# A change to a kernel

A Trainium2 kernel in raw Bass. Each change is traced through the code before it is run; then its result is given, and at the end why.

## The inputs

From the reference program:

~~~python
kernel_name = 'mk_gnn_resnorm_d4_gnn_r8_c5eed4'
~~~

The reference program's inputs, by name, type and shape:

~~~text
x: float32 [6250, 256]
src: int32 [100000]
dst: int32 [100000]
edge_attr_3: float32 [100000, 3]
edge_type_16: int32 [100000]
edge_type_20: int32 [100000]
edge_type_32: int32 [100000]
edge_weight1: float32 [100000, 1]
L0_gnn_bases: float32 [8, 256, 256]
L0_gnn_w_comp: float32 [32, 8]
L1_gnn_weight: float32 [16, 256, 256]
L1_gnn_gate_weight: float32 [16, 256, 1]
L2_gnn_W: float32 [256, 256]
L2_gnn_a_src: float32 [8, 32]
L2_gnn_a_dst: float32 [8, 32]
L2_gnn_edge_W: float32 [256, 3]
L2_gnn_edge_b: float32 [256]
L2_gnn_bias: float32 [256]
L3_gnn_weight: float32 [20, 256, 256]
~~~

## The kernel

This version passes the check below. Parts that the changes do not touch are left out, as marked.

~~~python
from contextlib import ExitStack
import concourse.bass as bass
from concourse import mybir
F32 = mybir.dt.float32
F32R = mybir.dt.float32r
I32 = mybir.dt.int32
U8 = mybir.dt.uint8
BF16 = mybir.dt.bfloat16
ALU = mybir.AluOpType
ACT = mybir.ActivationFunctionType
AX = mybir.AxisListType
P = 128
D = 256
# ... lines 14 to 18 left out
R0, R1, R3 = 32, 16, 20
# ... lines 20 to 27 left out
def build(nc, x, edges, dst_last, bases, w_compT, w1, gate1T, w2, w2T, a_src, a_dst, edge_wT,
# ... lines 29 to 31 left out
    NW1 = -(-N // P)
    TILES = edges.shape[0]
    STEPS = TILES + NW1 - 1
    SLOT = -(-STEPS // NW1)
# ... lines 36 to 46 left out
    LEAD = 2 * EDGES
    TURN = -(-(TILES - LEAD) // NW1)
    COL = PAIRS - EDGES
    assert PAIRS + INNER == STEPS and EDGES % 8 == 0 and LEAD + TURN * NW1 >= TILES and SLOT * NW1 >= TILES + NW1 + 1
    assert all(m + k * (TILES - m) // NW1 <= min(TILES, LEAD + TURN * k) for m in range(EDGES + 1) for k in range(1, NW1 + 1))
    assert NWIN % 2 == 0 and KP + G <= KC * P and KP % QS == 0 and QM % BLK == 0 and KP < 256 * 4 and STEPS <= KP <= SLOT * NW1 and NW1 < 64
# ... lines 53 to 58 left out
    table3 = nc.dram_tensor("table3", (NW1 * P, R3 * D), F32).ap()
# ... lines 60 to 64 left out
    x1_dram = nc.dram_tensor("x1_dram", (NW1 * P, D), F32).ap()
    x2_dram = nc.dram_tensor("x2_dram", (NW1 * P, D), F32).ap()
    with ExitStack() as ctx:
# ... lines 68 to 135 left out
        assert BASES * 2 * OS == P and R0 * D + SLOTS * 512 <= 2 * NSC and 4 * BW + SLOTS * 512 <= 2 * NSC and R0 * D + 1024 <= NWIN * D
        assert 2 * CC == 512 and OQ == 8
# ... lines 138 to 148 left out
        WS = 2 * R3 * D
        S_BANKS = R3 * D // 512
# ... lines 151 to 160 left out
        s_xt_high_of, s_xt_low_of = (work_r[:, at:at + 512].rearrange("p (u c n) -> p u c n", u=2, c=2) for at in (128, 640))
# ... lines 162 to 167 left out
        W_STEP = [3 + 3 * b for b in range(S_BANKS)]
        assert 0 < EARLY < S_BANKS and W_STEP[-1] < 2 * SLOT
        assert WS + WS // 4 <= 2 * NSC + 16 - HW_ and HW_ <= 3 * KP // 4 and 4 * CH * HEADS <= 128
        assert KP % CH == 0 and BLK == CH and WS + WS // 4 <= 2 * NSC and S_BANKS % 2 == 0
# ... lines 172 to 182 left out
        f_unit = [A[:, WF + v * 2048:WF + (v + 1) * 2048] for v in range(2)]
        f_raw = [A[:, WF + 4096:WF + 4096 + 1024].rearrange("p (c n) -> p c n", c=2), targets1[:, :].rearrange("p (c n) -> p c n", c=2)]
        f_xin = onehot[:, 0:4, :].rearrange("p (u c) e -> p u (c e)", u=2)
        f_xs = onehot[:, 4:8, :].rearrange("p (u c) e -> p u (c e)", u=2)
        e_marks = A[:, 0:G * P].rearrange("p (s e) -> p s e", e=P)
        w2nat = work[:, 0:512].rearrange("p (c a) -> p c a", c=2)
        xb = A[:, 1536:2048].rearrange("p (u c) -> p u c", u=2)
        gat_stage = A[:, 2048:2048 + 2 * W2C].rearrange("p (u c) -> p u c", u=2)
        bias_row = work[:, 1568:1568 + D]
        part, rest = targets1[0:96, 0:HROW // 2].bitcast(BF16), targets1[0:96, HROW // 2:HROW // 2 + HROW]
# ... lines 193 to 201 stand in the diff
        alphaT = W[:, 0:NSC]
        keyT = XF[:, 8:8 + NSC]
        key_copies = [XF[:, 16 + NSC + u * 512:16 + NSC + (u + 1) * 512] for u in range(2)]
        maxT = W[:, NSC:2 * NSC]
        penalty = XF[:, 7:8 + NSC]
        prefix = A[:, NSC + 8:2 * NSC + 8]
        span = KC * P
        scratch = R0 * D + 1024
        dl_i = XF[0:NW1, scratch:scratch + TILES].bitcast(I32)
        dl_f = XF[0:NW1, scratch + 784:scratch + 784 + TILES]
# ... lines 212 to 217 left out
        recf, parts, rows32, rows16 = ([flat_ring[:, at + u * n:at + (u + 1) * n] for u in range(2)]
                                       for at, n in ((1344, 5 * P), (2624, 9 * P // 2), (3776, P), (4032, P // 2)))
# ... lines 220 to 222 left out
        assert TILES <= 784 and scratch + 1568 + 2 * span <= NWIN * D and scratch + 3 * FIELDS * P <= NWIN * D and KP <= 832 and 4032 + P <= U * GROW
# ... lines 224 to 238 left out
        assert span + P <= 1024 and 1024 + 4 * PAIRS + EDGES <= 1568 and PAIRS <= P and EDGES <= 64
# ... lines 240 to 263 left out
        L_TURNS = [(k, w, q) for k in range(NSB) for w in range(blocks_of(k)) for q in range(OQ)]
        L_AT = {turn: t for t, turn in enumerate(L_TURNS)}
# ... lines 266 to 270 left out
        assert NSB >= C0 + 2 * KC + 2 and all(L_AT[k, 0, 0] == 16 * k for k in range(C0 + 2 * KC + 2))
        def items_before(t):
            return sum(at < t for at in U_ITEMS)
# ... lines 274 to 277 left out
        W_AT = {step: n for n, step in enumerate(W_STEPS)}
        W_TICK = [[W_AT[step] for step in (("pair", g), ("inner", g - EDGES)) if step in W_AT] for g in range(TILES)]
        assert len(W_STEPS) == STEPS
# ... lines 281 to 283 left out
        def steps_by(p):
            return sum(len(w) for w in W_TICK[0:LEAD + TURN * (p + 1)])
        class Walk:
            def __init__(self, name, rounds, rels, tcol, table_, held):
                self.rounds, self.rels, self.tcol, self.table = rounds, rels, tcol, table_
                self.held = held.rearrange("p (s c) -> p s c", c=D)
                self.onehot_ready, self.step_done, self.added = (sem(f"{name}_{n}") for n in ("onehot_ready", "step_done", "added"))
# ... lines 291 to 297 left out
        f_x_in, f_x_out, f_raw_in, f_unit_free = ([sem(f"f_{n}{u}") for u in range(2)] for n in ("x_in", "x_out", "raw_in", "unit_free"))
        (f_w_high, f_w_low, f_ln, f_var, f_std, f_normed, f_turned, f_xt_high, f_xt_ready, f_gate_full, f_gate_ready, f_bank_full,
# ... lines 300 to 303 left out
        walk3 = Walk("s3", 2, R3, 2, table3.rearrange("n c -> (n c)"), W[:, G * P:G * P + EDGES * D])
        assert EDGES * D <= WF + 4096 and G * P + EDGES * D <= 2 * NSC and NR == 16
# ... lines 306 to 321 left out
        s_w_high, s_w_low, s_xt_high, s_xt_ready, s_bank_full, s_bank_free = (
# ... lines 323 to 330 left out
        def run(eng, parts):
            for n, (name, what) in enumerate(PHASES):
# ... lines 333 to 338 left out
        def table_place(t, s):
            _, w, q = L_TURNS[t]
# ... lines 341 to 345 left out
        def _(sp):
# ... lines 347 to 349 left out
            def layer0_transfers(_):
                rows = table.rearrange("(w p) (t c) -> w t p c", p=P, t=2)
                x_rows = x.rearrange("(k w p) c -> k p w c", p=P, w=2)
                def load_x(k):
                    if k >= 2:
                        sp.wait_ge(l_turned, k - 1)
                    sp.dma_start(l_x[k % 2], x_rows[k]).then_inc(l_x_in[k % 2], 16)
# ... lines 357 to 373 left out
                load_x(0)
                for i in range(P // OS):
                    sp.dma_start(comb_row[i * OS:(i + 1) * OS, :], w_compT[i % BASES].partition_broadcast(OS)).then_inc(u_coef, 16)
                load_x(1)
                sp.dma_start(dl_i, dst_last.partition_broadcast(NW1)).then_inc(u_last, 16)
                for k in range(NSB):
                    if k + 2 < NSB:
                        load_x(k + 2)
# ... lines 382 to 410 left out
            def fused_transfers(_):
                tab = walk1.table.rearrange("(w p c) -> w p c", p=P, c=R1 * D)
                x_rows = x.rearrange("(w p) c -> w p c", p=P)
                x1_rows = x1_dram.rearrange("(w p) c -> w p c", p=P)
                at = {}
                def place_of(k):
                    _, (reg,) = nc.values_load_multi_w_load_instructions(
                        order[0:1, k:k + 1], engines=[sp.engine], min_val=0, max_val=NW1 - 1,
                        skip_runtime_bounds_check_because="the order is a permutation of the windows")
                    at[k] = reg
                def load_x(k):
                    place_of(k)
                    sp.dma_start(f_xin[:, k % 2, :], x_rows[bass.ds(at[k], 1)].squeeze(0)).then_inc(f_x_in[k % 2], 16)
                def store_unit(q, v):
                    sp.wait_ge(f_bank_free, 8 * q + 4 * v + 4)
                    sp.dma_start(tab[bass.ds(at[q], 1), :, v * 2048:(v + 1) * 2048].squeeze(0), f_unit[v]).then_inc(f_unit_free[v], 16)
                sp.dma_start(gate_w[:, :, :], gate1T.rearrange("(c p) r -> p c r", p=P)).then_inc(f_gate_in, 16)
                sp.dma_start(walk_dst[:, 0:STEPS], dloc[:, 0:STEPS]).then_inc(v_kept, 16)
                for b in range(8):
                    if b == 2:
                        load_x(0)
                        load_x(1)
                    if b >= 2:
                        sp.wait_ge(f_w_low, b - 1)
                    for c in range(2):
# ... lines 436 to 451 stand in the diff
                sp.wait_ge(f_x_out[0], 16 * ((NW1 + 1) // 2))
                sp.wait_ge(f_x_out[1], 16 * (NW1 // 2))
            def gat_transfers(wk):
                x1_rows = x1_dram.rearrange("(w p) c -> w p c", p=P)
                x2_rows = x2_dram.rearrange("(w p) c -> w p c", p=P)
                at = {}
                def load_x(k):
                    _, (reg,) = nc.values_load_multi_w_load_instructions(
                        order[0:1, k:k + 1], engines=[sp.engine], min_val=0, max_val=NW1 - 1,
                        skip_runtime_bounds_check_because="the order is a permutation of the windows")
                    at[k] = reg
                    g = NW1 + k
                    sp.dma_start(f_xin[:, g % 2, :], x1_rows[bass.ds(at[k], 1)].squeeze(0)).then_inc(f_x_in[g % 2], 16)
                head_loads()
                load_x(0)
                load_x(1)
                for k in range(NW1):
                    g = NW1 + k
                    sp.wait_ge(g_biased, k + 1)
                    sp.dma_start(x2_rows[bass.ds(at[k], 1)].squeeze(0), xb[:, g % 2, :]).then_inc(f_x_out[g % 2], 16)
                    if k + 2 < NW1:
                        load_x(k + 2)
# ... lines 474 to 476 left out
                    sp.dma_start(gat_rows[bass.ds(at[k], 1)].squeeze(0), gat_stage[:, k % 2, 0:GROW]).then_inc(g_stored[k % 2], 16)
                for u in range(2):
                    sp.wait_ge(g_stored[u], 16 * ((NW1 + 1 - u) // 2))
                    sp.wait_ge(f_x_out[u], 16 * NW1)
            def spill(_):
# ... lines 482 to 484 left out
                def attributes(i, h):
                    for j in range(3):
                        sp.dma_start(attrT[32 * j:32 * j + 9, h % 2, :].rearrange("c (k e) -> c k e", e=P),
                                     attr_dram[bass.ds(i * RU + h * G, G)].rearrange("k c e -> c k e")).then_inc(a_attr[h % 2], 16)
                    sp.dma_start(place[:, h % 2, :], place_dram[bass.ds(i * RH + h, 1)].squeeze(0).partition_broadcast(P)).then_inc(a_attr[h % 2], 16)
                attributes(0, 0)
                with sp.Fori(0, RITERS) as i:
                    for h in range(RH):
# ... lines 493 to 495 left out
                        sp.dma_start(rows_dram[bass.ds(i * RH + h, 1)].squeeze(0).rearrange("p (s c) -> p s c", c=GROW),
# ... lines 497 to 506 left out
            def keep_ex(_):
# ... lines 508 to 510 left out
                for b in range(0, S_BANKS, 2):
# ... lines 512 to 517 left out
                sp.wait_ge(s_raw_early, 16 * (S_BANKS // 2 + 1))
            def sum_transfers(_):
# ... lines 520 to 522 left out
                at = {}
                def load_x(k):
                    _, (reg,) = nc.values_load_multi_w_load_instructions(
                        order[0:1, k:k + 1], engines=[sp.engine], min_val=0, max_val=NW1 - 1,
                        skip_runtime_bounds_check_because="the order is a permutation of the windows")
                    at[k] = reg
                    g = 2 * NW1 + k
                    sp.dma_start(f_xin[:, g % 2, :], x2_rows[bass.ds(at[k], 1)].squeeze(0)).then_inc(f_x_in[g % 2], 16)
# ... lines 531 to 535 left out
                    sp.dma_start(s_ex[:, c % 4], ex_dram[:, c % QB, c // QB, :].rearrange("p (k h) -> p k h", h=HEADS)
                                 ).then_inc(s_ex_in[c % 4], 16)
                    if c >= 4:
                        load_rows_of(c)
                def store_unit(q, v):
                    sp.wait_ge(s_bank_free, S_BANKS * q + S_BANKS // 2 * (v + 1))
                    sp.dma_start(tab[bass.ds(at[q], 1), :, v * WS // 4:(v + 1) * WS // 4].squeeze(0), s_unit[v]).then_inc(s_unit_free[v], 16)
                for c in range(4):
                    load_rows(c)
                load_weights(1, EARLY, S_BANKS, s_raw_late)
# ... lines 546 to 552 stand in the diff
                        if s % CH == 0 and 4 <= c < CHUNKS:
                            load_rows(c)
                        if j == 10 and 0 <= p < NW1:
                            g = 2 * NW1 + p
                            sp.wait_ge(f_normed, g + 1)
# ... lines 558 to 568 stand in the diff
                for u in range(2):
                    sp.wait_ge(s_unit_free[u], 16 * NW1)
                    sp.wait_ge(f_x_out[u], 16 * ((3 * NW1 + 1 - u) // 2))
            def last_stores(wk):
                x3_rows = x3_dram.rearrange("(w p) c -> w p c", p=P)
                full = out[0:(NW1 - 1) * P, :].rearrange("(w p) c -> p w c", p=P)
                at = {}
                def load_x(k):
                    _, (reg,) = nc.values_load_multi_w_load_instructions(
                        order[0:1, k:k + 1], engines=[sp.engine], min_val=0, max_val=NW1 - 1,
                        skip_runtime_bounds_check_because="the order is a permutation of the windows")
                    at[k] = reg
                    g = 3 * NW1 + k
                    sp.dma_start(f_xin[:, g % 2, :], x3_rows[bass.ds(at[k], 1)].squeeze(0)).then_inc(f_x_in[g % 2], 16)
                load_x(0)
                load_x(1)
                for p in range(NW1):
                    sp.wait_ge(f_normed, 3 * NW1 + p + 1)
                    sp.dma_start(out[bass.ds(at[p] * P, ROWS), :], last_acc[0:ROWS, bass.ds(at[p], 1), :].squeeze(1)).then_inc(stored, 16)
                    if p + 2 < NW1:
                        load_x(p + 2)
# ... lines 590 to 594 left out
        def _(pool):
            def layer0_records(_):
# ... lines 597 to 608 left out
                for c in range(2 * KC):
# ... lines 610 to 612 left out
                    pool.indirect_dma_start(out=rec[c % 3].rearrange("p f e -> p (f e)").bitcast(I32), out_offset=None,
                                            in_=edges.rearrange("t f e -> t (f e)"),
                                            in_offset=bass.IndirectOffsetOnAxis(ap=tile[:, c % KC:c % KC + 1], axis=0)).then_inc(u_rec[c % 3], 16)
            def fused_gathers(wk):
# ... lines 617 to 619 left out
                for e in range(EDGES):
                    if e >= NR:
                        pool.wait_ge(got[e % NR], wk.edge_arrived(e - NR))
                    pool.indirect_dma_start(out=wk.held[:, e, :], out_offset=None, in_=src,
                                            in_offset=bass.IndirectOffsetOnAxis(ap=idx[:, e:e + 1], axis=0)).then_inc(got[e % NR], 16)
                for m in range(INNER):
# ... lines 626 to 629 left out
                    pool.indirect_dma_start(out=f_ring[:, m % NR, :], out_offset=None, in_=src,
                                            in_offset=bass.IndirectOffsetOnAxis(ap=idx[:, EDGES + m:EDGES + m + 1], axis=0)).then_inc(got[m % NR], 16)
            def scores(_):
                with pool.Fori(0, RITERS) as i:
                    for h, place_ in enumerate(score_rows):
# ... lines 635 to 637 left out
                        for j in range(G):
                            pool.indirect_dma_start(out=place_[:, j, :], out_offset=None, in_=gat_table,
                                                    in_offset=bass.IndirectOffsetOnAxis(ap=ix[:, h, j:j + 1], axis=0)
                                                    ).then_inc(got_half[h], 16)
            def clear(_):
                pool.wait_ge(m_below, 1)
                pool.memset(XF[:, 0:NW1 * GROW], 0.0)
            def weigh(_):
# ... lines 646 to 663 left out
        def _(dve):
# ... lines 665 to 821 left out
            def records_of_steps(c, j):
# ... lines 823 to 830 left out
                if j in (6, 8, 12):
                    if j == 6 and c >= 2:
                        dve.wait_ge(u_attr, 64 * (c - 1))
                    ch(dve.tensor_copy(parts_[:, (6, 8, 12).index(j)], attrs))
                if j in (7, 11):
                    ch(dve.tensor_tensor(attrs, attrs, parts_[:, (7, 11).index(j)], ALU.subtract))
# ... lines 837 to 854 left out
            def layer0(_):
# ... lines 856 to 891 left out
                for t, (k, w, q) in enumerate(L_TURNS):
# ... lines 893 to 904 left out
            def register_of(table_, k, most):
                _, (reg,) = nc.values_load_multi_w_load_instructions(
# ... lines 907 to 909 left out
            def row_norm(wk, stage_, p, j, acc_):
                g = stage_ * NW1 + p
                h = f_xin[:, g % 2, :]
                if j == 1 and acc_ is not None:
                    at = register_of(order, p, NW1 - 1)
                    dve.wait_ge(f_x_in[g % 2], 16 * (g // 2 + 1))
                    dve.wait_ge(wk.added, steps_by(p))
                    dve.scalar_tensor_tensor(h, acc_[:, bass.ds(at, 1), :].squeeze(1), 0.0, h, ALU.max, ALU.add).then_inc(f_ln, 1)
                if j == 2:
                    dve.wait_ge(f_ln, 3 * g + 1)
                    dve.bn_stats(row6[:, g % 2, :], h).then_inc(f_ln, 1)
# ... lines 921 to 927 stand in the diff
                if g >= 2:
                    dve.wait_ge(f_x_out[g % 2], 16 * (g // 2))
                    dve.wait_ge(f_turned, g - 1)
                dve.wait_ge(f_ln, 3 * g + 3)
                dve.tensor_scalar(f_xs[:, g % 2, :], f_xin[:, g % 2, :], moments[:, g % 2, 0:1], moments[:, g % 2, 3:4],
                                  ALU.subtract, ALU.mult).then_inc(f_normed, 1)
            def fused_steps(wk, acc_, marks_, banks, rows, dst):
                def mark(n):
                    c = column(n)
                    return dve.tensor_scalar(marks_[:, n % G, :], iota[:, :], dst[:, c:c + 1], norm[:, c:c + 1], ALU.is_equal,
                                             ALU.mult).then_inc(wk.onehot_ready, 1)
                def add(n):
# ... lines 940 to 947 left out
                    a = acc_[:, bass.ds(window, 1), :].squeeze(1)
# ... lines 949 to 955 left out
                for k in range(NW1 + 1):
                    for j in range(TURN):
                        g = LEAD + k * TURN + j
# ... lines 959 to 962 left out
            def fused(wk):
# ... lines 964 to 973 left out
                    dve.wait_ge(f_turned, p + 1)
                    dve.tensor_copy(xt_high[:, p % 2, :, :], turned(p)).then_inc(f_xt_high, 1)
                def xt_low_part(p):
                    dve.wait_ge(f_xt_high, p + 1)
                    dve.tensor_tensor(xt_low[:, p % 2, :, :], turned(p), xt_high[:, p % 2, :, :].bitcast(F32), ALU.subtract).then_inc(f_xt_ready, 1)
                def rows(k, j):
                    p = k - 1
                    if (k, j) in F_LOWS:
                        low(F_LOWS.index((k, j)))
# ... lines 983 to 993 stand in the diff
            def gat(wk):
                dve.scalar_tensor_tensor(idx[:, 0:TILES], srcf[:, 0:TILES], float(wk.rels), types[:, wk.tcol, 0:TILES], ALU.mult, ALU.add).then_inc(v_idx, 1)
                ch(dve.memset(small[:, :], 0.0))
                ch(dve.memset(enc_w[:, :], 0.0))
                dve.sem_inc(z_zero, 1)
                ch(dve.memset(X[:, :, :], 0.0))
                def bias_part(p):
                    g = NW1 + p
                    dve.wait_ge(f_normed, g + 1)
                    dve.wait_ge(f_x_out[g % 2], 16 * (g // 2))
                    dve.tensor_tensor(xb[:, g % 2, :], f_xs[:, g % 2, :], bias_row, ALU.add).then_inc(g_biased, 1)
# ... lines 1005 to 1009 left out
                def rows(k, j):
# ... lines 1011 to 1016 left out
                    if j == 7:
                        normalise_row(NW1 + p)
# ... lines 1019 to 1024 left out
            def last(wk):
                dve.wait_ge(v_walk, 16)
                ch(dve.memset(A[:, 0:NWIN * D], 0.0))
                def rows(k, j):
# ... lines 1029 to 1033 left out
                    if j == 7:
                        at = register_of(order, p, NW1 - 1)
                        dve.wait_ge(f_ln, 3 * g + 3)
                        dve.tensor_scalar(last_acc[:, bass.ds(at, 1), :].squeeze(1), f_xin[:, g % 2, :], moments[:, g % 2, 0:1], moments[:, g % 2, 3:4],
                                          ALU.subtract, ALU.mult).then_inc(f_normed, 1)
                fused_steps(wk, last_acc, last_marks, SB1, rows, srcf)
                dve.wait_ge(f_normed, 4 * NW1)
# ... lines 1041 to 1054 left out
            def scores(_):
# ... lines 1056 to 1089 left out
                with dve.Fori(0, RITERS) as i:
                    for h in range(RH):
# ... lines 1092 to 1111 left out
                        dve.tensor_tensor(alpha[:, bass.ds(i * RU + h * G, G), :], S[:, :, :],
                                          score_rows[h][:, :, 0:HEADS], ALU.add).then_inc(a_alpha, 1)
                        dve.wait_ge(a_alpha, i * RH + (h + 2))
                        dve.tensor_copy(ix[:, h, :], idx[:, bass.ds(i * RU + (h * G + RU), G)]).then_inc(gs_ready, 1)
                dve.wait_ge(gs_ready, RH * RITERS + RH)
            def softmax(_):
# ... lines 1118 to 1188 left out
            def attention_sum(_):
# ... lines 1190 to 1192 left out
                def low(b):
                    bank = slice(b * 512, (b + 1) * 512)
                    dve.wait_ge(s_w_high, b + 1)
                    dve.tensor_tensor(s_low[:, :, bank], s_raw[:, :, bank], s_high[:, :, bank].bitcast(F32), ALU.subtract).then_inc(s_w_low, 1)
                def residual(p, j):
# ... lines 1198 to 1200 left out
                    heads_of = f_xs[:, g % 2, :].rearrange("p (h d) -> p h d", d=HD)
                    if j == 0:
                        dve.wait_ge(s_added, min(STEPS, SLOT * (p + 1)))
                        window_of[0] = register_of(order, p, NW1 - 1)
                        dve.tensor_scalar(inverse, s_acc[:, bass.ds(window_of[0], 1), 0:HEADS].squeeze(1), 1e-10, None, ALU.max).then_inc(s_ln, 1)
# ... lines 1206 to 1208 left out
                    if j == 2:
                        dve.wait_ge(s_ln, 3 * p + 2)
                        if g >= 2:
                            dve.wait_ge(f_x_out[g % 2], 16 * (g // 2))
                            dve.wait_ge(f_turned, g - 1)
                        dve.tensor_tensor(heads_of, s_acc[:, bass.ds(window_of[0], 1), HEADS:GROW].squeeze(1).rearrange("p (h d) -> p h d", d=HD),
                                          inverse.unsqueeze(2).to_broadcast([P, HEADS, HD]), ALU.mult).then_inc(s_ln, 1)
                    if j == 3:
                        dve.wait_ge(s_ln, 3 * p + 3)
                        dve.wait_ge(f_x_in[g % 2], 16 * (g // 2 + 1))
                        dve.tensor_tensor(h, h, f_xs[:, g % 2, :], ALU.add).then_inc(f_ln, 1)
                def turned(p):
                    return ps[:, SB, 0:D].rearrange("p (c n) -> p c n", c=2)
                def xt_high_part(p):
                    if p >= 2:
                        dve.wait_ge(s_bank_full, S_BANKS * (p - 1))
# ... lines 1225 to 1234 left out
                for k in range(NW1 + 1):
                    p = k - 1
                    for j in range(SLOT):
                        s = k * SLOT + j
                        if s < STEPS:
# ... lines 1240 to 1242 left out
                            dve.wait_ge(s_done, s + 1)
                            if s:
                                dve.wait_ge(s_added, s)
                            a = s_acc[:, bass.ds(window, 1), :].squeeze(1)
                            dve.tensor_tensor(a, a, ps[:, s % SB, 0:GROW], ALU.add).then_inc(s_added, 1)
                            window = window_next
                            if s % CH == CH - 1 and c + 2 < CHUNKS:
                                mark(c + 2)
                        if s in W_STEP:
                            low(W_STEP.index(s))
# ... lines 1253 to 1263 stand in the diff
                      "scores": scores, "softmax": softmax, "sum": attention_sum})
        @block.scalar
        def _(act):
            def layer0_copies(_):
                act.wait_ge(c_made, 1)
                act.activation(comb_high, comb_raw, ACT.Copy).then_inc(c_high, 1)
                act.wait_ge(loaded, seen[0])
                for c in range(2):
                    for h in range(2):
                        for s in range(2):
# ... lines 1274 to 1295 left out
                for t, (k, w, q) in enumerate(L_TURNS):
# ... lines 1297 to 1304 left out
            def fused_copies(wk):
# ... lines 1306 to 1309 left out
                def gates_of(q):
                    act.wait_ge(f_gate_full, q + 1)
                    act.activation(gate[:, q % 2, :], ps[:, SB, D:D + R1], ACT.Sigmoid).then_inc(f_gate_ready, 1)
                def evacuate_bank(q, b):
                    v = b // 4
                    if b % 4 == 0 and q >= 1:
                        act.wait_ge(f_unit_free[v], 16 * q)
                    if b == 0:
                        act.wait_ge(f_gate_ready, q + 1)
                    act.wait_ge(f_bank_full, 8 * q + b + 1)
                    bank = ps[:, SB + 1 + b % 4, :]
                    for i in range(2):
                        ins = act.activation(f_unit[v][:, (b % 4) * 512 + i * D:(b % 4) * 512 + (i + 1) * D], bank[:, i * D:(i + 1) * D],
# ... lines 1323 to 1338 stand in the diff
                    deviation(3 * NW1 + p)
            def gat_copies(wk):
                for p in range(NW1):
                    _, (at,) = nc.values_load_multi_w_load_instructions(
                        order[0:1, p:p + 1], engines=[act.engine], min_val=0, max_val=NW1 - 1,
                        skip_runtime_bounds_check_because="the order is a permutation of the windows")
                    deviation(NW1 + p)
                    act.wait_ge(g_out, p + 1)
                    if p >= 2:
                        act.wait_ge(g_stored[p % 2], 16 * (p // 2))
                    bank = ps[:, SB1 + 1 + p % 2, :]
                    row = hbuf[:, bass.ds(at, 1), :].squeeze(1).rearrange("p (h d) -> p h d", d=HD + 1)
# ... lines 1351 to 1354 left out
            def scores(_):
# ... lines 1356 to 1367 left out
            def softmax(_):
# ... lines 1369 to 1376 left out
            def sum_copies(_):
# ... lines 1378 to 1390 left out
                        act.wait_ge(s_raw_late, 16)
                    act.activation(s_high[:, :, bank], s_raw[:, :, bank], ACT.Copy).then_inc(s_w_high, 1)
                def evacuate_bank(q, b):
                    v, n = b // (S_BANKS // 2), b % (S_BANKS // 2)
                    if n == 0 and q >= 1:
                        act.wait_ge(s_unit_free[v], 16 * q)
                    act.wait_ge(s_bank_full, S_BANKS * q + b + 1)
                    act.activation(s_unit[v][:, n * 512:(n + 1) * 512], ps[:, SB + 1 + (S_BANKS * q + b) % SBANKS, :], ACT.Copy).then_inc(s_bank_free, 1)
                for c in range(2):
                    exps(c)
# ... lines 1401 to 1407 stand in the diff
                            exps(s // CH + 2)
                        if s % 2 == 1 and 3 <= s // 2 + 3 < HALVES:
# ... lines 1410 to 1421 stand in the diff
        @block.tensor
        def _(pe):
            def setup_item(t, n):
                early = len(U_EARLY)
                half = span // 2
                if n == 0:
                    pe.wait_ge(u_keys, 1)
                    for u, diag in enumerate((diag_key, diag_inner, diag_count, diag_new)):
                        ins = pe.matmul(ps[0:NW1, 0, u * 64:u * 64 + NW1], ones_rows[:, 0:NW1], diag, start=True, stop=True)
                if n in (1, 2):
# ... lines 1432 to 1445 left out
                if early <= n < early + 2 * KC:
                    c, late = (n - early) // 2, (n - early) % 2
                    if late == 0:
# ... lines 1449 to 1463 left out
            def layer0_products(_):
# ... lines 1465 to 1474 left out
                def base_products(k, q):
# ... lines 1476 to 1481 left out
                    for h in range(2):
                        for n, (w, rows, c) in enumerate(terms):
# ... lines 1484 to 1486 left out
                def combine(t):
# ... lines 1488 to 1496 left out
                    for h in range(2):
                        for n, (rows, c) in enumerate(terms):
# ... lines 1499 to 1510 left out
                for t, (k, w, q) in enumerate(L_TURNS):
# ... lines 1512 to 1522 left out
            def steps(wk, g, marks_, banks, entries):
                for n in W_TICK[g]:
                    kind, m = W_STEPS[n]
                    if kind == "pair" and m % 8 == 0:
                        _, entries[:] = nc.values_load_multi_w_load_instructions(
                            order[0:1, 64 + m:64 + m + 8], engines=[pe.engine], min_val=0, max_val=EDGES - 1,
                            skip_runtime_bounds_check_because="a pair's entry counts the tiles of the list's head, at most all of them")
                    pe.wait_ge(wk.onehot_ready, n + 1)
                    if kind == "pair":
                        if m < EDGES:
                            pe.wait_ge(got[m % NR], wk.edge_arrived(m))
                        rows = wk.held[:, bass.ds(entries[m % 8], 1), :].squeeze(1)
# ... lines 1535 to 1540 left out
            def fused_products(wk):
                def turn_row(p):
                    if p >= 1:
                        pe.wait_ge(f_gate_ready, p)
                    pe.wait_ge(f_normed, p + 1)
                    for c in range(2):
                        ins = pe.transpose(ps[:, SB, c * P:(c + 1) * P], f_xs[:, p % 2, c * P:(c + 1) * P], ident[:, :])
                    ins.then_inc(f_turned, 1)
                def gate_products(q):
                    pe.wait_ge(f_xt_ready, q + 1)
                    for n in range(4):
                        ins = pe.matmul(ps[:, SB, D:D + R1], (xt_high, xt_low)[n // 2][:, q % 2, n % 2, :].bitcast(F32), gate_w[:, n % 2, :],
                                        start=(n == 0), stop=(n == 3))
                    ins.then_inc(f_gate_full, 1)
                def bank_products(q, b):
                    m = 8 * q + b
                    if m >= 4:
                        pe.wait_ge(f_bank_free, m - 3)
                    terms = [(xt_high, f_high, c) for c in range(2)] + [(xt_high, f_low, c) for c in range(2)] + [(xt_low, f_high, c) for c in range(2)]
                    for n, (rows, w, c) in enumerate(terms):
                        ins = pe.matmul(ps[:, SB + 1 + b % 4, :], rows[:, q % 2, c, :], w[:, c, b * 512:(b + 1) * 512],
                                        start=(n == 0), stop=(n == len(terms) - 1))
                    ins.then_inc(f_bank_full, 1)
                entries = []
# ... lines 1565 to 1583 stand in the diff
                    steps(wk, g, last_marks, SB1, entries)
            def gat_products(wk):
                def head_vectors():
                    pe.wait_ge(g_loaded, head_count[0])
                    for c in range(2):
                        for k in range(2):
                            ins = pe.matmul(ps[:, 7, 16 * c:16 * c + 16], w2nat[:, k, c * P:(c + 1) * P], small[:, 16 * k:16 * k + 16],
                                            start=(k == 0), stop=(k == 1))
                        ins.then_inc(z_ps, 1)
                def turn_row(p):
                    g = NW1 + p
                    if p >= 1:
                        pe.wait_ge(g_xt, p)
                    pe.wait_ge(f_normed, g + 1)
                    for c in range(2):
                        ins = pe.transpose(ps[:, SB1, c * P:(c + 1) * P], f_xs[:, g % 2, c * P:(c + 1) * P], ident[:, :])
                    ins.then_inc(f_turned, 1)
# ... lines 1601 to 1613 left out
                for k in range(NW1 + 1):
                    p = k - 1
                    for j in range(TURN):
                        g = LEAD + k * TURN + j
# ... lines 1618 to 1621 left out
                        if p >= 0 and j == 9:
                            turn_row(p)
                        if p >= 0 and j == 13:
                            out_row(p)
            def scores(_):
# ... lines 1627 to 1636 left out
                with pe.Fori(0, RITERS) as i:
                    for h in range(RH):
                        _, regs = nc.values_load_multi_w_load_instructions(
                            win[0:1, bass.ds(i * RU + h * G, G)], engines=[pe.engine], min_val=0, max_val=NWIN - 1,
                            skip_runtime_bounds_check_because="a step's window counts windows that have begun, at most all of them")
                        pe.wait_ge(a_attr[h % 2], i * (64 * RH // 2) + (h // 2 * 64 + 64))
                        for q in range(4):
# ... lines 1644 to 1652 left out
                            for k in range(2):
                                j = 2 * q + k
                                ins = pe.matmul(ps[:, 4 + 2 * e + k, 0:HROW], targets[h % 2][:, j, :], hbuf[:, bass.ds(regs[j], 1), :].squeeze(1),
                                                start=True, stop=True)
                            ins.then_inc(a_hd, 1)
            def softmax(_):
# ... lines 1659 to 1684 left out
            def sum_products(_):
# ... lines 1686 to 1698 left out
                def turn_row(p):
                    g = 2 * NW1 + p
                    if p >= 1:
                        pe.wait_ge(s_xt_ready, p)
                    pe.wait_ge(f_normed, g + 1)
                    for c in range(2):
                        ins = pe.transpose(ps[:, SB, c * P:(c + 1) * P], f_xs[:, g % 2, c * P:(c + 1) * P], ident[:, :])
                    ins.then_inc(f_turned, 1)
                def bank_products(q, b):
                    m = S_BANKS * q + b
                    if m >= SBANKS:
                        pe.wait_ge(s_bank_free, m - SBANKS + 1)
                    terms = [(s_xt_high_of, s_high, c) for c in range(2)] + [(s_xt_high_of, s_low, c) for c in range(2)] + [(s_xt_low_of, s_high, c) for c in range(2)]
                    for n, (rows, w, c) in enumerate(terms):
                        ins = pe.matmul(ps[:, SB + 1 + m % SBANKS, :], rows[:, q % 2, c, :], w[:, c, b * 512:(b + 1) * 512],
# ... lines 1714 to 1733 stand in the diff
    import numpy as np
    import concourse.bacc as bacc
    from concourse.bass_utils import run_bass_kernel_spmd
    v = {k: np.asarray(a) for k, a in inputs.items()}
    E, N = v["dst"].shape[0], v["x"].shape[0]
    tiles = -(-E // P)
    pad = tiles * P - E
    def edge_rows(a, fill=0):
        return np.pad(np.ascontiguousarray(a), (0, pad), constant_values=fill).view(np.int32).reshape(tiles, 1, P)
    attr = v["edge_attr_3"]
# ... lines 1744 to 1762 left out
~~~

## The check

Each version is built for the chip and then run in the instruction-level simulator with its race detector on. The run must end, and the outputs must be finite and agree with the reference within bounds. A version can fail by a data race, a semaphore race, a deadlock, NaN or inf, wrong values, a read of memory that it has not written, or a refusal by the build. The simulator fills memory that was never written with NaN and refuses most reads of bytes that still belong to an earlier tile.

## Change 1, to the kernel above

~~~diff
--- before.py
+++ after.py
@@ -193,9 +193,11 @@
         src_kept = A[:, 5000:5000 + KP]
         SB1 = 4
         F_LOWS = [(0, 1), (0, 3), (0, 6), (0, 9), (0, 12), (1, 4), (1, 8), (1, 10)]
-        F_TICKS = (1, 2, 4, 6, 8, 9, 11, 13)
-        assert TURN == 14
-        BANK_TICKS = [1 + b * 15 // (R3 * D // 512) for b in range(R3 * D // 512)]
+        F_TICKS = [11 + b * TURN // 8 for b in range(8)]
+        S_TICKS = [11 + b * SLOT // S_BANKS for b in range(S_BANKS)]
+        assert TURN == 14 and SLOT == 17
+        def banks_at(ticks, turn, k, j, late=0):
+            return [(k - 1 - (t + late) // turn, b) for b, t in enumerate(ticks) if (t + late) % turn == j and 0 <= k - 1 - (t + late) // turn < NW1]
         assert 2048 + 2 * W2C <= 5000 and 1024 + 2 * W2C <= 1568
         assert 8 * 512 == R1 * D and WF + 6 * 2 * D + G * P <= 2 * NSC and WF + 4096 + 1024 <= 2 * NSC + 16
         assert NSC + 1280 + 4 * HROW <= 2 * NSC - U * GROW
@@ -436,16 +438,16 @@
                         sp.dma_start(f_raw[b % 2][:, c, :].rearrange("p (r o) -> p r o", o=D),
                                      w1[2 * b:2 * b + 2, c * P:(c + 1) * P, :].rearrange("r p o -> p r o")).then_inc(f_raw_in[b % 2], 16)
                 for k in range(1, NW1 + 2):
-                    p, q = k - 1, k - 2
-                    if q >= 0:
-                        store_unit(q, 0)
-                    if p < NW1:
-                        sp.wait_ge(f_normed, p + 1)
-                        sp.dma_start(x1_rows[bass.ds(at[p], 1)].squeeze(0), f_xs[:, p % 2, :]).then_inc(f_x_out[p % 2], 16)
-                        if p + 2 < NW1:
-                            load_x(p + 2)
-                    if q >= 0:
-                        store_unit(q, 1)
+                    p = k - 1
+                    for j in range(TURN):
+                        if p < NW1 and j == 7:
+                            sp.wait_ge(f_normed, p + 1)
+                            sp.dma_start(x1_rows[bass.ds(at[p], 1)].squeeze(0), f_xs[:, p % 2, :]).then_inc(f_x_out[p % 2], 16)
+                            if p + 2 < NW1:
+                                load_x(p + 2)
+                        for v in range(2):
+                            for q, _ in banks_at([F_TICKS[4 * v + 3]], TURN, k, j, 2):
+                                store_unit(q, v)
                 for v in range(2):
                     sp.wait_ge(f_unit_free[v], 16 * NW1)
                 sp.wait_ge(v_kept, 16)
@@ -546,7 +548,7 @@
                 load_x(0)
                 load_x(1)
                 for k in range(NW1 + 2):
-                    p, q = k - 1, k - 2
+                    p = k - 1
                     for j in range(SLOT):
                         s = k * SLOT + j
                         c = s // CH + 3
@@ -558,11 +560,9 @@
                             sp.dma_start(x3_rows[bass.ds(at[p], 1)].squeeze(0), f_xs[:, g % 2, :]).then_inc(f_x_out[g % 2], 16)
                             if p + 2 < NW1:
                                 load_x(p + 2)
-                        if j == 11 and q >= 0:
-                            store_unit(q, 0)
-                        if j == 2 and q >= 1:
-                            store_unit(q - 1, 1)
-                store_unit(NW1 - 1, 1)
+                        for v in range(2):
+                            for q, _ in banks_at([S_TICKS[S_BANKS // 2 * (v + 1) - 1]], SLOT, k, j, 3):
+                                store_unit(q, v)
                 sp.wait_ge(s_done, STEPS)
                 sp.wait_ge(v_idx, 2)
                 sp.dma_start(srcf[:, 0:STEPS], walk_dst[:, 0:STEPS]).then_inc(v_walk, 16)
@@ -921,7 +921,7 @@
                 if j == 3:
                     dve.wait_ge(f_ln, 3 * g + 2)
                     dve.bn_aggr(moments[:, g % 2, 0:2], row6[:, g % 2, :]).then_inc(f_var, 1)
-                if j == 6:
+                if j == 5:
                     dve.wait_ge(f_std, g + 1)
                     dve.reciprocal(moments[:, g % 2, 3:4], moments[:, g % 2, 2:3]).then_inc(f_ln, 1)
             def normalise_row(g):
@@ -983,11 +983,11 @@
                     if k == 0:
                         return
                     row_norm(wk, 0, p, j, X)
-                    if j == 7:
+                    if j == 6:
                         normalise_row(p)
-                    if j == 11:
+                    if j == 8:
                         xt_high_part(p)
-                    if j == 12:
+                    if j == 9:
                         xt_low_part(p)
                 fused_steps(wk, X, f_marks, SB, rows, dloc)
                 dve.wait_ge(f_xt_ready, NW1)
@@ -1253,11 +1253,11 @@
                         if k >= 1:
                             residual(p, j)
                             row_norm(None, 2, p, j - 2, None)
+                            if j == 7:
+                                normalise_row(2 * NW1 + p)
                             if j == 9:
-                                normalise_row(2 * NW1 + p)
-                            if j == 14:
                                 xt_high_part(p)
-                            if j == 15:
+                            if j == 10:
                                 xt_low_part(p)
                 dve.wait_ge(s_xt_ready, NW1)
             run(dve, {"fused": fused, "layer0": layer0, "gat": gat, "last": last,
@@ -1323,16 +1323,14 @@
                                              ACT.Copy, scale=gate[:, q % 2, 2 * b + i:2 * b + i + 1])
                     ins.then_inc(f_bank_free, 1)
                 for k in range(NW1 + 2):
-                    p, q = k - 1, k - 2
+                    p = k - 1
                     for j in range(TURN):
-                        if 0 <= p < NW1 and j == 5:
+                        for q, b in banks_at(F_TICKS, TURN, k, j, 1):
+                            evacuate_bank(q, b)
+                        if 0 <= p < NW1 and j == 4:
                             deviation(p)
-                        if q >= 0 and j == 1:
-                            gates_of(q)
-                        if q >= 0:
-                            for b in range(8):
-                                if j == min(F_TICKS[b] + 1, TURN - 1):
-                                    evacuate_bank(q, b)
+                        if 0 <= p < NW1 and j == 11:
+                            gates_of(p)
                 act.wait_ge(f_bank_free, 8 * NW1)
             def last_deviations(_):
                 for p in range(NW1):
@@ -1401,7 +1399,7 @@
                 for m in range(3):
                     row_high(m)
                 for k in range(NW1 + 2):
-                    p, q = k - 1, k - 2
+                    p = k - 1
                     for j in range(SLOT):
                         s = k * SLOT + j
                         if s % CH == 1 and s // CH + 2 < CHUNKS:
@@ -1410,12 +1408,10 @@
                             row_high(s // 2 + 3)
                         if s + 1 in W_STEP:
                             high(W_STEP.index(s + 1))
-                        if 0 <= p < NW1 and j == 7:
+                        if 0 <= p < NW1 and j == 6:
                             deviation(2 * NW1 + p)
-                        if q >= 0:
-                            for b in range(S_BANKS):
-                                if j == BANK_TICKS[b] + 1:
-                                    evacuate_bank(q, b)
+                        for q, b in banks_at(S_TICKS, SLOT, k, j, 1):
+                            evacuate_bank(q, b)
                 act.wait_ge(s_bank_free, S_BANKS * NW1)
             run(act, {"layer0": layer0_copies, "fused": fused_copies, "last": last_deviations, "gat": gat_copies,
                       "scores": scores, "softmax": softmax, "sum": sum_copies})
@@ -1565,19 +1561,19 @@
                 for g in range(LEAD):
                     steps(wk, g, f_marks, SB, entries)
                 for k in range(NW1 + 2):
-                    p, q = k - 1, k - 2
+                    p = k - 1
                     for j in range(TURN):
                         g = LEAD + k * TURN + j
                         if g < TILES:
                             steps(wk, g, f_marks, SB, entries)
-                        if q >= 0 and j == 0:
+                        if 0 <= p < NW1 and j == 7:
+                            turn_row(p)
+                        if 0 <= p < NW1 and j == 11:
                             pe.wait_ge(f_gate_in, 16)
                             pe.wait_ge(f_w_low, 8)
-                            gate_products(q)
-                        if q >= 0 and j in F_TICKS:
-                            bank_products(q, F_TICKS.index(j))
-                        if 0 <= p < NW1 and j == 9:
-                            turn_row(p)
+                            gate_products(p)
+                        for q, b in banks_at(F_TICKS, TURN, k, j):
+                            bank_products(q, b)
             def last_products(wk):
                 entries = []
                 for g in range(TILES):
@@ -1714,20 +1710,19 @@
                                         start=(n == 0), stop=(n == len(terms) - 1))
                     ins.then_inc(s_bank_full, 1)
                 for k in range(NW1 + 2):
-                    p, q = k - 1, k - 2
+                    p = k - 1
                     for j in range(SLOT):
                         s = k * SLOT + j
                         if s < STEPS:
                             step(s)
-                        if q >= 0:
-                            if j == 0:
+                        if 0 <= p < NW1 and j == 8:
+                            turn_row(p)
+                        for q, b in banks_at(S_TICKS, SLOT, k, j):
+                            if b == 0:
                                 pe.wait_ge(s_xt_ready, q + 1)
-                                pe.wait_ge(s_w_low, S_BANKS)
-                            for b in range(S_BANKS):
-                                if j == BANK_TICKS[b]:
-                                    bank_products(q, b)
-                        if 0 <= p < NW1 and j == 12:
-                            turn_row(p)
+                            if q == 0:
+                                pe.wait_ge(s_w_low, b + 1)
+                            bank_products(q, b)
             run(pe, {"fused": fused_products, "layer0": layer0_products, "last": last_products, "gat": gat_products,
                      "scores": scores, "softmax": softmax, "sum": sum_products})
 def kernel(**inputs):
~~~

### Trace

1. Hunks in diff order.
- `F_TICKS` and the new `S_TICKS` become offsets from 11; `banks_at` is new, `BANK_TICKS` goes, and `SLOT == 17` is asserted.
- Fused SP: `x1` stores and `store_unit` move to ticks (`f_unit_free`, `f_bank_free`, `f_x_out`).
- Sum SP: `store_unit` moves to ticks (`s_unit_free`, `s_bank_free`).
- `row_norm`: the reciprocal moves from j 6 to 5, for every walk.
- Fused DVE: normalise 7→6, `xt_high_part` 11→8, `xt_low_part` 12→9.
- Sum DVE: 9→7, 14→9, 15→10.
- Fused ACT: evacuation, deviation 5→4, gates one turn earlier.
- Sum ACT: deviation 7→6, evacuation by `S_TICKS`.
- Fused PE: `turn_row` 9→7, gate and banks one turn earlier (PSUM banks SB and SB+1..SB+4).
- Sum PE: `turn_row` 12→8, banks earlier, and the wait on `s_w_low` changes from `S_BANKS` to `b + 1`.

2. The schedules by hand. `F_TICKS` = 11, 12, 14, 16, 18, 19, 21, 23 over a turn of 14. On PE, banks 0 and 1 of q run at k=q+1, j=11 and 12; banks 2..7 run at k=q+2, j=0, 2, 4, 5, 7, 9. With R3=20 and D=256, `S_BANKS` is 10 and `S_TICKS` = 11, 12, 14, 16, 17, 19, 21, 22, 24, 26 over 17. The largest sums with lateness are 25 (fused SP) and 29 (sum SP), both quotient 1. So the last window q=NW1-1 ends at k=NW1+1, which `range(NW1 + 2)` and `range(1, NW1 + 2)` contain. No bank or store is dropped, and k=0 yields a negative q, which is filtered.

3. Do the absolute counts still match program order? `f_bank_full` is awaited at 8q+b+1. Bank 7 of q is at k=q+2, j=9, and bank 0 of q+1 is at j=11 of that turn, so PE issues in m order. ACT adds 1 to each tick and keeps the order. In the sum, bank 9 of q is at j=9 and the next bank 0 at j=11. The counts hold.

4. Fused xt slots. DVE writes `xt_high[:, p % 2]` at k=p+1, j=8 after `f_turned` p+1. That transpose follows bank 7 of p-2 (k=p, j=9) on PE. The Trainium skill's TensorE page says matmuls start and complete in program order, so the readers of the slot have finished. The low half goes the same way.

5. PSUM bank SB in the fused phase. `turn_row(p)` waits `f_gate_ready` p. ACT raises that after reading the gate columns of p-1, whose products waited `f_xt_ready` p, after both DVE reads. `gate_products(p)` waits `f_xt_ready` p+1. One engine at a time uses the bank. `gates_of(p)` overwrites slot `p % 2`, last read by the evacuation of p-2 at ACT k=p, j=10, and covered by its wait on `f_gate_full`, which PE raises after bank 7 of p-1 waited `f_bank_free`.

6. Could the first fused window deadlock? PE at k=1, j=11 waits `f_w_low` 8; `F_LOWS[7]` is (1,10). SP's load of raw bank 7 waits `f_w_low` 6, met by low 5 at (1,4). Lines 1306 to 1309 are left out; if ACT makes all the highs there before its loop, deviation(0) follows high 7, which needs only low 5 at j=4. DVE first waits for that deviation at j=5. The reciprocal moved to exactly the tick after the low it needs, so the chain ends.

7. Middle window, cross-waits. DVE j=5 waits ACT deviation j=4, behind evacuations at j=1 and 3, behind PE banks at j=0 and 2. PE j=7 waits DVE j=6; DVE j=8 waits PE j=7; PE j=11 waits DVE j=9; ACT gates j=11 follow. Bank 6 at j=7 needs bank 2 free (ACT j=1); the next bank 0 at j=11 needs bank 4 free (ACT j=5). Every edge points to an earlier tick.

8. Fused stores. `store_unit(q,0)` falls at k=q+2, j=4 and waits 8q+4; bank 3 is evacuated at j=3. `store_unit(q,1)` falls at j=11, with bank 7 evacuated at j=10. ACT's evacuation (q,0) at k=q+1, j=12 waits `f_unit_free[0]` 16q, from the store of q-1 at k=q+1, j=4. For unit 1, bank 4 of q at k=q+2, j=5 needs the store from k=q+1, j=11. SP's `f_normed` wait at j=7 is met by DVE j=6. No cycle appears.

9. Shared `row_norm`. In gat and last, `f_std` is now awaited at j=5 after `f_var` at j=3. `last_deviations` only loops. Gat's ACT reaches deviation after `g_out` of the previous row, made at PE j=13 of the previous turn. The `f_ln` increments stay in the order 3g+1, 3g+2, 3g+3.

10. Sum DVE. `row_norm` receives j-2, so stats, aggregate and reciprocal fall at 4, 5, 7. Normalise is also at 7, but it is called after `row_norm` and waits `f_ln` 3g+3. ACT deviation at 6 lies between. `turn_row` at 8 waits `f_normed`, xt follows at 9 and 10, bank 0 at 11 waits `s_xt_ready` q+1. `xt_high_part` waits `S_BANKS * (p - 1)`, reached at k=p, j=9.

11. The weakened `s_w_low` wait. Lows run at s=3+3b: 3, 6, ..., 30. PE starts bank 0 of q=0 at s=17+11=28 with a wait of 1; bank 9 runs at s=34+9=43 with a wait of 10. `low(b)` waited `s_w_high` b+1 first, so count b+1 covers the high and low columns of bank b. Later windows issue after the q=0 waits on the same queue. ACT at s=29 issues high 9 before evacuation (0,0), so no stall arises.

12. Does evacuation (0,0) at s=29 overwrite something low 9 reads at s=30? `s_unit[0]` could do so only if it aliased `s_raw` or `s_high`, and those definitions are left out. The printed asserts `WS + WS // 4 <= 2 * NSC` and its companion size a region for a weight plane plus a unit of WS//4, which reads as placement beyond the plane. The old code waited for all ten lows first, so this remains an open point rather than a finding.

13. Sum stores and banks. Stores fall at k=q+2, j=3 and j=12, after evacuations at j=1 and j=10. Next-window evacuation of bank 0 at k=q+2, j=12 waits the j=3 store; bank 5 at k=q+3, j=3 waits the j=12 store. SP's chunk loads lead by three chunks, so these waits do not starve `exps`.

14. Weighing. Waits, counts and tails agree on both pipelines. The riskiest new access is the early evacuation into `s_unit`, with `s_w_low` b+1 closing the weight reads but an unseen placement for the unit. A race there is the main residual risk; the printed lines point to a pass.

Verdict before the run: it passes the check (chance of passing: 76 in 100).

### Result

The version passed the check. It also gave the right result on a Trainium2 chip.

## Why change 1 passed

A near version deadlocked:

~~~text
DeadlockException: Deadlock detected!
simulate(): machine quiescent with 37 timeline(s) still parked — deadlock:
  core 0 I-12159: parked on SemWait { wait: SyncWait { sync_type: semaphore, id: 244, ant_name: Some("s_split_high"), wait_mode: sem_ge_imm, wait_value: Some(19), wait_reg: None }, receive_overhead_ns: 35 }
  core 0 I-2531: parked on SemWait { wait: SyncWait { sync_type: semaphore, id: 241, ant_name: Some("s_done"), wait_mode: sem_ge_imm, wait_value: Some(32), wait_reg: None }, receive_overhead_ns: 0 }
[cut]
~~~

From that version to this one:

~~~diff
--- before.py
+++ after.py
@@ -1721,5 +1721,6 @@
                             if b == 0:
                                 pe.wait_ge(s_xt_ready, q + 1)
-                                pe.wait_ge(s_w_low, S_BANKS)
+                            if q == 0:
+                                pe.wait_ge(s_w_low, b + 1)
                             bank_products(q, b)
             run(pe, {"fused": fused_products, "layer0": layer0_products, "last": last_products, "gat": gat_products,
~~~

The easiest place to break is the first sum window on PE. With `S_TICKS` starting at 11, bank 0 of q=0 is issued at s = 17+11 = 28. The lows run on DVE at s = 3, 6, ..., 30, and `low(9)` comes after DVE's `dve.wait_ge(s_done, s + 1)` for s=30, a count of 31.

The near version waited there on `pe.wait_ge(s_w_low, S_BANKS)`, that is 10. PE had issued steps 0 to 28, so `s_done` stops at 29. DVE stops at s=29 wanting 30, with low 8 (s=27) done and `s_w_low` at 9. Neither moves. The message names waits on `s_done` >= 32 and `s_split_high` >= 19; these are likely other waiters starved behind that cycle, as the PE and DVE waits are not in the printed part.

`pe.wait_ge(s_w_low, b + 1)` breaks the cycle. Bank b at s = 28, 29, 31, ..., 43 needs only low b at 3+3b, always an earlier step, and it reads only that bank's columns. Before the change, the wait for 10 stood at k=2, j=0, s=34, after low 9 at s=30.

The deciding rule comes from the code: a wait must not need an increment that sits behind the waiting queue's own later work.

The trace in hindsight. Step 11 decided it: bank 0 at s=28 against the last low at s=30, with the wait reduced to `b + 1`. Some sentences are inexact, without bearing on the verdict: step 1 puts the fused gate and banks one turn earlier, but by step 2 only banks 0 and 1 leave turn q+2, and the gate moves only from k=q+2, j=0 to k=q+1, j=11; step 7 says every edge points to an earlier tick, but ACT's gates at j=11 wait for PE's gate products of the same tick, which do not wait for them. Step 6 rested on left-out lines for the fused highs, step 9 partly on the left-out gat rows, and step 12 on the left-out `s_unit` placement. The simulator's pass shows no race on that unit in its run, and the chip run gave the right result. Step 11 checked that the smaller wait suffices; it did not say that the old count of 10 would hang at s=28, which the near run shows.

To carry over. When consumer work on a queue is moved earlier, find the step at which each awaited increment is made and check that it does not depend on later work of the waiting queue; a whole-set wait may need to become a per-bank one.
